# A change to a kernel

A Trainium2 kernel in Tile for eight cores. Each change is traced through the code before it is run; then its result is given, and at the end why.

## The inputs

From the reference program:

~~~python
kernel_name = 'mk_macaron_d1_jaxref_r2_547caf'
~~~

The reference program's inputs, by name, type and shape, before any split over the cores:

~~~text
L0_attn_x: bfloat16 [2, 4096, 512]
L0_attn_Wq: bfloat16 [512, 512]
L0_attn_Wk: bfloat16 [512, 512]
L0_attn_Wv: bfloat16 [512, 512]
L0_attn_Wa: bfloat16 [512, 16]
L0_attn_ba: bfloat16 [16]
L0_attn_Wb: bfloat16 [512, 16]
L0_attn_bb: bfloat16 [16]
L0_attn_Wg: bfloat16 [512, 512]
L0_attn_Wo: bfloat16 [512, 512]
L0_attn_g_norm: bfloat16 [512]
L0_ffn_slot_init: bfloat16 [64, 512]
L0_ffn_slot_scale: bfloat16 [64, 1]
L0_ffn_w1: bfloat16 [256, 1024]
L0_ffn_b1: bfloat16 [256]
L0_ffn_w2: bfloat16 [64, 256]
L0_ffn_b2: bfloat16 [64]
L0_ffn_gru_wih: bfloat16 [1536, 512]
L0_ffn_gru_whh: bfloat16 [1536, 512]
L0_ffn_gru_bih: bfloat16 [1536]
L0_ffn_gru_bhh: bfloat16 [1536]
L0_ffn_wv: bfloat16 [512, 512]
L0_ffn_bv: bfloat16 [512]
L0_ffn_wo: bfloat16 [512, 512]
L0_ffn_bo: bfloat16 [512]
L0_ffn_tau: bfloat16 [1]
~~~

## The kernel

This version passes the check below. Parts that the changes do not touch are left out, as marked.

~~~python
from contextlib import ExitStack
import concourse.bass as bass
from concourse import mybir
from concourse.libnrt import ArmIdentity
from concourse.kernels.custom_comms.operand import get_peer_info
F32 = mybir.dt.float32
BF = mybir.dt.bfloat16
U32 = mybir.dt.uint32
AF = mybir.ActivationFunctionType
ALU = mybir.AluOpType
AX = mybir.AxisListType
GROUPS = [list(range(8))]
def input_shard_spec():
    return {"L0_attn_x": ("core_a", ("core_b", "hbm"), None)}
def c3(a):
    return a.rearrange("p (c t) -> p c t", t=32)
def v64(p):
    return p.rearrange("p (u n) -> p u n", n=64)
class K:
    def __init__(self, tc, ins, outs, es):
        self.tc, self.nc, self.ins, self.outs = tc, tc.nc, ins, outs
        self.const = es.enter_context(tc.sbuf_pool(name="const", bufs=1))
        self.rings = {r: es.enter_context(tc.psum_pool(name="ps_" + r, bufs=n))
                      for r, n in (("e", 2), ("n", 2), ("l", 2), ("c", 2))}
        self.turn = {"any": 0, "bg": 0}
        self.flip = 0
        self.wide = False
    def bank(self, ring, dt=F32):
        return self.rings[ring].tile([128, 512 if dt == F32 else 1024], dt, name="b_" + ring, tag="b_" + ring)
    def any(self, dt=F32):
        self.turn["any"] += 1
        return self.bank(("e", "n", "l", "c")[self.turn["any"] % 4] if self.wide else ("n", "l")[self.turn["any"] % 2], dt)
    def early(self, dt=F32):
        self.turn["bg"] += 1
        return self.bank(("e", "c")[self.turn["bg"] % 2], dt)
    def ev(self, out, in_, eng=None):
        nc = self.nc
        if eng is None:
            self.flip ^= 1
            eng = "a" if self.flip else "v"
        if eng == "a":
            nc.scalar.copy(out, in_)
        else:
            nc.vector.tensor_copy(out, in_)
    def load(self, pool, name, shape, src, eng=None):
        t = pool.tile(shape, BF, name=name)
        (eng or self.nc.sync).dma_start(out=t[:], in_=src)
        return t
    def loads(self, xp, tmp, ffa):
        nc, c, I = self.nc, self.const, self.ins
        A = lambda n: I["L0_attn_" + n]
        W = lambda n: I["L0_ffn_" + n]
        row = lambda a: a.rearrange("(a n) -> a n", a=1)
        self.xb = xp.tile([128, 8, 512], BF, name="xb")
# ... lines 55 to 59 left out
        def raw(name, w, rows, eng=None):
            pr = min(rows, 128)
            self.raw[name] = self.load(tmp, "raw_" + name, [pr, rows // pr, w.shape[1]], w.rearrange("(a p) c -> p a c", p=pr), eng)
# ... lines 63 to 66 left out
        self.vec = tmp.tile([34, 128], BF, name="vec")
# ... lines 68 to 74 left out
        def attn(names):
            for n in names:
                setattr(self, "w" + n, self.load(c, "w" + n, [128, 4, 512], A("W" + n).rearrange("(k p) n -> p k n", p=128)))
# ... lines 78 to 83 left out
        wab = tmp.tile([128, 2, 4, 16], BF, name="wabr")
# ... lines 85 to 87 left out
        self.wab = c.tile([128, 4, 128], BF, name="wab")
        nc.gpsimd.memset(self.wab[:], 0.0)
        bab = tmp.tile([128, 1], BF, name="babb")
# ... lines 91 to 94 left out
        self.bab = c.tile([128, 1], F32, name="bab")
        nc.gpsimd.tensor_copy(self.bab[:], bab[:])
    def constants(self, tmp):
        nc, c = self.nc, self.const
        def eye(name, dt, v):
            t = c.tile([128, 128], dt, name=name)
            nc.gpsimd.memset(t[:], 0.0)
            nc.gpsimd.affine_select(out=t[:], in_=t[:], compare_op=ALU.not_equal, fill=v,
                                    base=0, pattern=[[-1, 128]], channel_multiplier=1)
            return t
        self.ident = eye("ident", BF, 1.0)
        self.identf = eye("identf", F32, 1.0)
        self.ones = c.tile([128, 128], BF, name="ones")
# ... lines 108 to 111 left out
        self.warm = c.tile([128, 2], F32, name="warm")
        nc.vector.memset(self.warm[:], 0.0)
        self.set_gelu()
    def set_gelu(self):
        return self.nc.scalar.activation(self.warm[:, 1:2], self.warm[:, 0:1], AF.Gelu)
    def set_exp(self, after):
        self.nc.scalar.activation(self.warm[:, 1:2], after, AF.Exp)
    def spin(self, after, n):
        pw = self.bank("e")
        for _ in range(n):
            self.nc.tensor.matmul(pw[:], self.ones[:], after, start=True, stop=True)
    def constants2(self, tmp):
        nc, c = self.nc, self.const
        self.cv = c.tile([128, 1], F32, name="cv")
        for j, v in enumerate((-0.5, 0.0, 0.5, -0.5)):
            nc.gpsimd.memset(self.cv[32 * j:32 * j + 32, :], v)
        self.i32 = c.tile([128, 32], BF, name="i32")
        self.U = c.tile([128, 4, 128], BF, name="U")
        nc.gpsimd.memset(self.U[:], 0.0)
        m = tmp.tile([128, 2, 128], F32, name="mtmp")
# ... lines 132 to 144 left out
        self.sel = c.tile([64, 4, 4, 32], BF, name="sel")
        nc.gpsimd.memset(self.sel[:], 0.0)
        self.XH = [c.tile([128, 1024], BF, name=f"XH{e}") for e in range(2)]
        def hot(out, pat, base):
            nc.gpsimd.affine_select(out=out, in_=out, compare_op=ALU.not_equal, fill=1.0, base=base, pattern=pat, channel_multiplier=1)
# ... lines 150 to 159 left out
        self.ssel = c.tile([128, 2, 4, 128], BF, name="ssel")
# ... lines 161 to 166 left out
        self.perm = c.tile([128, 4, 8, 4], F32, name="perm")
# ... lines 168 to 173 left out
        fl = tmp.tile([128, 8, 4], F32, name="fl")
# ... lines 175 to 179 left out
        self.flags = c.tile([128, 4], F32, name="flags")
        nc.gpsimd.tensor_copy(self.flags[:], fl[:, bass.ds(self.pid, 1), :].rearrange("p a b -> p (a b)"))
        self.NI = c.tile([128, 2, 128], BF, name="NI")
        un = tmp.tile([128, 4], F32, name="un")
# ... lines 184 to 186 left out
    def transpose_w(self, pool, name, rows, kts, eng=None):
# ... lines 188 to 190 left out
        dst = pool.tile([128, len(kts), rows], BF, name="T_" + name)
# ... lines 192 to 199 left out
    def weights_front(self, tmp):
        nc, c = self.nc, self.const
        raw = self.raw["w1"]
        self.w1T = c.tile([128, 4, 256], BF, name="w1T")
        w1s = tmp.tile([128, 4, 256], BF, name="w1s")
# ... lines 205 to 210 left out
        self.w2T = c.tile([128, 2, 64], BF, name="w2T")
# ... lines 212 to 215 left out
        hs = tmp.tile([64, 512], F32, name="hs")
# ... lines 217 to 220 left out
        self.hsT = c.tile([128, 4, 64], F32, name="hsT")
        nc.scalar.copy(self.hsT[:].rearrange("p a b -> p (a b)"), pt[:, :256])
        self.hsb = tmp.tile([128, 4, 64], BF, name="hsb")
        nc.gpsimd.tensor_copy(self.hsb[:], self.hsT[:])
        sm = tmp.tile([128, 4], F32, name="sm")
        nc.vector.tensor_reduce(sm[:], self.hsT[:], axis=AX.X, op=ALU.add)
        smb = tmp.tile([128, 4], BF, name="smb")
# ... lines 228 to 230 left out
        self.bs = c.tile([128, 34], F32, name="bs")
        nc.scalar.copy(self.bs[:], pv[:, :34])
        self.hb = c.tile([128, 2], F32, name="hb")
# ... lines 234 to 238 left out
        self.its = c.tile([128, 1], F32, name="its")
# ... lines 240 to 242 left out
    def weights_gru(self, tmp, mine):
        nc = self.nc
        whhT = self.transpose_w(tmp, "whh", 384, range(4), "a")
        p = self.early()
        pv = p[:, :192].rearrange("p (a b) -> p a b", b=64)
        for m in range(3):
            for k in range(4):
                nc.tensor.matmul(pv[:, m, :], whhT[:, k, m * 128:(m + 1) * 128], self.hsb[:, k, :], start=k == 0, stop=k == 3)
        nc.scalar.copy(mine[:], p[:, :192])
    def weights_ih(self, ffa):
        self.wihT = self.transpose_w(ffa, "wih", 1536, range(4), "a")
    def weights_c(self, tmp):
        nc, c, bs, woT = self.nc, self.const, self.bs, self.woT
        bvb = tmp.tile([128, 4], BF, name="bvb")
        nc.vector.tensor_copy(bvb[:], bs[:, 26:30])
        p = self.early()
        for m in range(4):
            nc.tensor.matmul(p[0:1, :], bvb[:, m:m + 1], woT[:, m, :], start=m == 0, stop=False)
        nc.tensor.matmul(p[0:1, :], self.ones[0:1, 0:1], self.bo[:], start=False, stop=True)
        self.crow = c.tile([1, 512], BF, name="crow")
        nc.scalar.mul(self.crow[:], p[0:1, :], 0.5)
    def split_x(self, w, x):
        nc = self.nc
        self.xh = w.tile([128, 4, 512], BF, name="xh")
        for t in range(1, 8, 2):
            nc.gpsimd.tensor_copy(self.xh[:, t // 2, :], x[:, t, :])
    def got_gh(self, tmp, ffa, every):
        nc, bs = self.nc, self.bs
        self.gh = ffa.tile([128, 12, 64], F32, name="gh")
        self.bh = tmp.tile([128, 12], F32, name="bh")
        nc.vector.tensor_add(self.bh[:, 0:8], bs[:, 2:10], bs[:, 14:22])
        nc.vector.tensor_copy(self.bh[:, 8:12], bs[:, 22:26])
        b0 = (self.pid // 4) * 4
        src = every[:, bass.ds(b0, 4), :].rearrange("p q (i s) -> p q i s", i=3)
        bh = self.bh[:].rearrange("p (q i) -> p q i", i=3).unsqueeze(3).to_broadcast([128, 4, 3, 64])
        nc.vector.tensor_tensor(self.gh[:].rearrange("p (q i) s -> p q i s", i=3), src, bh, op=ALU.add)
        nc.vector.tensor_scalar_mul(self.gh[:, 8:12], self.gh[:, 8:12], 0.5)
    def weights_z(self, tmp, ffa):
# ... lines 281 to 283 left out
        self.zw = ffa.tile([128, 4, 512], BF, name="zw")
# ... lines 285 to 293 left out
    def rsqrt(self, w, name, out, v, pool=False, mul=1.0):
        en, shp = self.nc.gpsimd if pool else self.nc.vector, list(v.shape)
        y = w.tile(shp, F32, name=f"rq_y{name}")
        t = w.tile(shp, F32, name=f"rq_t{name}")
# ... lines 298 to 311 left out
    def ln_bn(self, w, x, hf):
        nc = self.nc
        st = w.tile([128, 4, 6], F32, name=f"st{hf}")
        mv = w.tile([128, 4, 2], F32, name=f"mv{hf}")
        for i in range(4):
            nc.vector.bn_stats(st[:, i, :], x[:, hf * 4 + i, :])
            nc.vector.bn_aggr(mv[:, i, :], st[:, i, :])
        return mv[:, :, 0], mv[:, :, 1]
    def ln_stats(self, w, tag, hf, pool=False):
        nc = self.nc
        s1, s2 = self.s1[:, 4 * hf:4 * hf + 4], self.s2[:, 4 * hf:4 * hf + 4]
        me = w.tile([128, 4], F32, name="me" + tag)
        sq = w.tile([128, 4], F32, name="sq" + tag)
        va = w.tile([128, 4], F32, name="va" + tag)
        rs = w.tile([128, 4], F32, name="rs" + tag)
        nm = w.tile([128, 4], F32, name="nm" + tag)
# ... lines 328 to 342 left out
    def sumsq(self, w, x, s2):
        junk = w.tile([128, 512], BF, name="junk")
        self.lastsq = self.nc.scalar.activation(junk[:], x, AF.Square, accum_out=s2).ins
    def ln_vals(self, w, tag, mean, var):
        nc = self.nc
        rs = w.tile([128, 4], F32, name="rs" + tag)
        nm = w.tile([128, 4], F32, name="nm" + tag)
        nc.vector.tensor_scalar(nm[:], var, 0.0, 1e-5, op0=ALU.max, op1=ALU.add)
        self.rsqrt(w, "ln" + tag, rs[:], nm[:])
        nc.vector.scalar_tensor_tensor(out=nm[:], in0=mean, scalar=-1.0, in1=rs[:], op0=ALU.mult, op1=ALU.mult)
        return rs, nm
# ... lines 354 to 368 left out
    def front_begin(self, w):
        self.fw = w
        self.xn = w.tile([128, 8, 512], BF, name="xn")
        self.hT = w.tile([128, 2, 1024], BF, name="hT")
        self.m8 = w.tile([128, 8, 8], F32, name="m8")
        self.lr = w.tile([128, 8, 64], F32, name="lrx")
        self.ex = w.tile([128, 8, 64], F32, name="ex")
        self.al = w.tile([128, 8, 64], BF, name="al")
        self.smx = w.tile([128, 8], F32, name="smx")
        self.alT = w.tile([64, 1024], BF, name="alT")
# ... lines 379 to 423 left out
    def gather(self, cc, i, out, src):
        cc.remote_dma_broadcast_einops(out, src, remote_sem=cc.sems[i], repeat="R p f -> S p R f")
    def gru_init(self):
        nc, gh = self.nc, self.gh
        self.gp = [self.any()[:, :256].rearrange("p (a b) -> p a b", b=64) for _ in range(3)]
        for pv, m0 in zip(self.gp, (0, 4, 8)):
            if m0 < 8:
                nc.tensor.matmul(pv, self.identf[:], gh[:, m0:m0 + 4, :], start=True, stop=False, skip_group_check=True)
            else:
                for i in range(4):
                    last = nc.tensor.matmul(pv[:, i, :], self.binr[0:1, i * 128:(i + 1) * 128], self.ones[0:1, :64], start=i == 0, stop=False, skip_group_check=True)
        self.ginit = last.ins
    def ffn_back(self, w, x, xout, every, half=None, late=None):
        nc = self.nc
        b0 = (self.pid // 4) * 4
        s2 = w.tile([128, 2, 320], F32, name="s2")
        nc.vector.tensor_add(s2[:], every[:, bass.ds(b0, 2), 0:320], every[:, bass.ds(b0 + 2, 2), 0:320])
        gi = w.tile([128, 5, 64], F32, name="gi")
# ... lines 442 to 444 left out
        gib = w.tile([128, 4, 64], BF, name="gib")
# ... lines 446 to 459 left out
        r = w.tile([128, 4, 64], F32, name="rgru")
        n = w.tile([128, 4, 64], F32, name="ngru")
        zz = w.tile([128, 4, 64], F32, name="zgru")
# ... lines 463 to 467 left out
        d = w.tile([128, 4, 64], F32, name="dgru")
        nc.vector.scalar_tensor_tensor(out=d[:], in0=zz[:], scalar=1.0, in1=self.hsT[:], op0=ALU.add, op1=ALU.mult)
        nc.vector.scalar_tensor_tensor(out=n[:], in0=zz[:], scalar=-1.0, in1=n[:], op0=ALU.add, op1=ALU.mult)
        hn = w.tile([128, 4, 64], BF, name="hn")
# ... lines 472 to 475 left out
        last = nc.tensor.matmul(p[:64, :], self.ones[0:1, :64], self.crow[:], start=False, stop=True)
        with self.tc.issue_after(last.ins):
            self.spin(self.zw[:, 0, :], 3)
        z = w.tile([64, 512], BF, name="z")
        nc.scalar.copy(z[:, 0:256], p[:64, 0:256])
        nc.vector.tensor_copy(z[:, 256:512], p[:64, 256:512])
        for t in range(8):
            p = self.any()
            lm = nc.tensor.matmul(p[:], self.alT[:, t * 128:(t + 1) * 128], z[:], start=True, stop=half is not None or t % 2 == 0)
            if half is None and t % 2:
                nc.tensor.matmul(p[:], self.ident[:], self.xh[:, t // 2, :], start=False, stop=True)
                nc.scalar.copy(xout[:, t, :], p[:])
            elif half is None:
                nc.vector.tensor_add(xout[:, t, :], p[:], x[:, t, :])
            else:
                nc.vector.scalar_tensor_tensor(out=xout[:, t, :], in0=p[:], scalar=1.0, in1=x[:, t, :], op0=ALU.mult, op1=ALU.add,
                                               accum_out=self.s1[:, t:t + 1])
                self.sumsq(w, xout[:, t, :], self.s2[:, t:t + 1])
        if half is not None:
            with self.tc.issue_after(lm.ins):
                self.spin(self.zw[:, 0, :], 5)
            half()
    def q4(self, out, lhsT, rhs, start=True, stop=True):
        for j in range(4):
            s = slice(32 * j, 32 * j + 32)
            r = self.nc.tensor.matmul(out[s], lhsT[s], rhs[s], start=start, stop=stop, tile_position=(32 * j, 32 * j), skip_group_check=True)
        return r
    def bd(self, dst, src, eng="v"):
        nc = self.nc
        for j in range(4):
            s = slice(32 * j, 32 * j + 32)
            if eng == "v" or eng == "va" and j < 2:
                nc.vector.tensor_copy(dst[s, :, s], src[s])
            elif eng in ("a", "va"):
                nc.scalar.copy(dst[s, :, s], src[s])
            elif eng == "d":
                nc.sync.dma_start(out=dst[s, :, s], in_=src[s])
            else:
                self.lastbd = nc.gpsimd.tensor_copy(dst[s, :, s].bitcast(U32), src[s].bitcast(U32)).ins
    def prep_scratch(self, hf):
        t = [self.YQ[g][:, e, :].bitcast(F32) for g in ((3, 2) if hf else (1, 0)) for e in range(2)]
        self.scr[hf] = t
    def prep_proj(self, hf):
        nc, mm, sc, xT = self.nc, self.nc.tensor.matmul, self.sc, self.xT
        lr = self.scr[hf][0]
        tok = slice(hf * 512, hf * 512 + 512)
        KQ = [self.kq.tile([128, 2, 512], BF, name="kq", tag="kq") for g in range(4)]
        self.KQ[hf] = KQ
        sqs = []
        def norms(g):
            for e in range(2):
                mm(pss[:], self.ssel[:, e, g, :], sqs[2 * g + e][:], start=g == 0 and e == 0, stop=g == 3 and e == 1)
        for g in range(4):
            for e, wt in ((0, self.wk), (1, self.wq)):
                p = self.bank("c" if hf else ("n", "l", "e")[len(sqs) % 3])
                for k in range(4):
                    mm(p[:], wt[:, k, g * 128:(g + 1) * 128], xT[:, k, tok], start=k == 0, stop=k == 3)
                sq = sc.tile([128, 512], BF, name="sq", bufs=4)
                if e == 0:
                    nc.scalar.copy(KQ[g][:, e, :], p[:])
                    nc.vector.tensor_mul(sq[:], KQ[g][:, e, :], KQ[g][:, e, :])
                else:
                    nc.vector.tensor_copy(KQ[g][:, e, :], p[:])
                    nc.scalar.square(sq[:], p[:])
                sqs.append(sq)
            if g == 0:
                pss = self.bank("l" if hf else "c")
            else:
                norms(g - 1)
            if g < 3:
                yield 0
        norms(3)
        nc.vector.tensor_scalar_max(lr, pss[:], 1e-24)
        yield 0
    def prep_sig(self, hf):
        nc, mm, xT = self.nc, self.nc.tensor.matmul, self.xT
        lr, ls, t1, lc = self.scr[hf]
        tok = slice(hf * 512, hf * 512 + 512)
        pz = self.bank("c")
        for k in range(4):
            mm(pz[:], self.wab[:, k, :], xT[:, k, tok], start=k == 0, stop=k == 3)
        nc.scalar.activation(t1, pz[:], AF.Abs, bias=self.bab[:])
        nc.vector.tensor_scalar(ls, pz[:], self.bab[:], 0.0, op0=ALU.add, op1=ALU.min)
        nc.scalar.activation(t1, t1, AF.Exp, scale=-1.0)
    def prep_log(self, hf):
        nc = self.nc
        lr, ls, t1, lc = self.scr[hf]
        nc.scalar.activation(t1, t1, AF.Ln, bias=1.0)
    def prep_scan(self, hf):
        nc = self.nc
        lr, ls, t1, lc = self.scr[hf]
        nc.vector.tensor_sub(ls, ls, t1)
        nc.vector.tensor_tensor_scan(lc, self.rst[:].rearrange("p a b -> p (a b)"), ls, 0.0, op0=ALU.mult, op1=ALU.add)
        nc.gpsimd.tensor_copy(t1[0:16], ls[32:48])
        nc.gpsimd.tensor_copy(t1[32:48], ls[32:48])
        nc.gpsimd.tensor_copy(t1[64:128], lc[64:128])
        nc.vector.tensor_sub(t1[0:16], t1[0:16], ls[0:16])
        nc.vector.tensor_add(t1[0:16], t1[0:16], lc[0:16])
    def prep_fin(self, hf):
        nc, mm = self.nc, self.nc.tensor.matmul
        XH, AR = self.XH, self.AR
        lr, ls, t1, lc = self.scr[hf]
        tm = t1
        tok = slice(hf * 512, hf * 512 + 512)
        nc.scalar.activation(lr, lr, AF.Ln)
        self.set_exp(lr[:, 0:1])
        nc.gpsimd.tensor_copy(c3(AR[96:112]), c3(lc[96:112])[:, :, 31:32].to_broadcast([16, 16, 32]))
        nc.vector.scalar_tensor_tensor(out=AR[0:96], in0=lr[0:96], scalar=self.cv[0:96], in1=tm[0:96], op0=ALU.mult, op1=ALU.add)
        nc.vector.tensor_copy(XH[0][0:16, tok], AR[0:16])
        nc.vector.tensor_sub(XH[0][32:48, tok], AR[0:16], XH[0][0:16, tok])
        nc.vector.scalar_tensor_tensor(out=lc[0:16], in0=lr[96:112], scalar=-0.5, in1=tm[96:112], op0=ALU.mult, op1=ALU.add)
        nc.gpsimd.tensor_copy(XH[1][0:16, tok], lc[0:16])
        nc.gpsimd.tensor_sub(XH[1][32:48, tok], lc[0:16], XH[1][0:16, tok])
        pf = self.bank("c")
        mm(pf[:], self.perm[:].rearrange("p a b c -> p (a b c)"), AR[:], start=True, stop=True)
        ROW = ls.rearrange("p (c r) -> p c r", r=32)
        nc.vector.transpose(ls, pf[:])
        FX, U, L = self.FX[hf], self.U, self.L[hf]
        Y = ROW[:, :, 8:12].rearrange("p c g -> p g c")
        nc.vector.tensor_scalar_mul(U[:, :, 16:32], Y, -1.0)
        nc.vector.scalar_tensor_tensor(out=U[:, :, 48:64], in0=Y, scalar=-1.0, in1=U[:, :, 16:32], op0=ALU.mult, op1=ALU.subtract)
        pt = self.bank("c", BF)
        for g in range(4):
            nc.tensor.transpose(pt[:, g * 128:(g + 1) * 128], U[:, g, :], self.ident[:])
        nc.scalar.copy(L[:].rearrange("p g n -> p (g n)"), pt[:, :512])
        nc.vector.tensor_sub(ROW[:, :, 8:12], ROW[:, :, 12:16], ROW[:, :, 8:12])
        nc.scalar.activation(FX[:], ROW[:, :, 0:16], AF.Exp)
        nc.vector.tensor_scalar_mul(FX[:, :, 0:4], FX[:, :, 0:4], -1.0)
    def block(self, bi, g, hf):
        nc, mm, bp = self.nc, self.nc.tensor.matmul, self.bp
        KQ = self.KQ[hf][g]
        FX, L = self.FX[hf], self.L[hf]
        tok = slice(hf * 512, hf * 512 + 512)
        xT, XH = self.xT, self.XH
        tr = nc.vector.transpose
        par = bi % 2
        nr = f"n{bi % 4}"
        NCZ = self.NCZ[bi % 3]
        bc = lambda a: FX[:, :, 4 * a + g:4 * a + g + 1].to_broadcast([128, 16, 32])
        KB = self.newbd("k", c3(KQ[:, 0, :]), "d")
        KR = bp.tile([128, 16, 32], BF, name="KR", bufs=1)
        tr(KR[:].rearrange("p c t -> p (c t)"), KQ[:, 0, :])
        D = bp.tile([128, 16, 64], BF, name="D", bufs=1)
        for e in range(2):
            p = self.bank("e")
            kr = 96 if e == 0 else 128
            mm(p[:], L[0:kr, g, :], XH[e][0:kr, tok], start=True, stop=True)
            nc.scalar.activation(D[:, :, 32 * e:32 * e + 32], c3(p[:]), AF.Exp)
        yield 0
        NT = bp.tile([128, 16, 32], BF, name="NT", bufs=1)
        KP = bp.tile([128, 16, 64], BF, name="KP", bufs=5)
        RHS = bp.tile([128, 16, 64], BF, name="RHS", bufs=4)
        nc.gpsimd.tensor_mul(RHS[:, :, 0:32], KR[:], bc(0))
        nc.gpsimd.tensor_mul(KP[:, :, 0:32], KR[:], bc(2))
        for b in range(2):
            p = self.bank("e")
            pv = v64(p[:])
            us8 = slice(8 * b, 8 * b + 8)
            for u in range(8):
                t0 = (8 * b + u) * 32
                mm(pv[:, u, :].rearrange("p (a b) -> p a b", a=2), KB[:, 8 * b + u, :], KQ[:, :, t0:t0 + 32], start=True, stop=True)
            nc.vector.scalar_tensor_tensor(out=NT[:, us8], in0=pv[:, :, 0:32], scalar=-1.0, in1=D[:, us8, 0:32], op0=ALU.mult, op1=ALU.mult)
            nc.vector.tensor_mul(KP[:, us8, 32:64], pv[:, :, 32:64], D[:, us8, 32:64])
        NB = self.newbd(nr, NT[:], "v")
        LN = bp.tile([128, 16, 64], BF, name="LP1", bufs=4)
        tr(LN[:, :, 32:64], NT[:])
        yield 0
        p = self.bank("e")
        for k in range(4):
            mm(p[:], self.wv[:, k, g * 128:(g + 1) * 128], xT[:, k, tok], start=k == 0, stop=k == 3)
        VT = bp.tile([128, 512], BF, name="VT", bufs=1)
        nc.scalar.copy(VT[:], p[:])
        p = self.bank("e")
        mm(p[:], self.sel[:, g].rearrange("p a b -> p (a b)"), XH[1][0:64, tok], start=True, stop=True)
        AQ = bp.tile([128, 512], BF, name="AQ", bufs=1)
        nc.scalar.activation(AQ[:], p[:], AF.Exp)
        IQ = bp.tile([128, 16, 64], BF, name="IQ", bufs=4)
        VR = bp.tile([128, 16, 32], BF, name="VR", bufs=1)
        tr(VR[:].rearrange("p c t -> p (c t)"), VT[:])
        nc.gpsimd.tensor_mul(IQ[:, :, 0:32], self.i32[:].unsqueeze(1).to_broadcast([128, 16, 32]), bc(3))
        yield 0
        for lev in range(5):
            lo = 0 if lev < 4 else 32
            if lev == 0:
                p = self.bank("n")
                pv = c3(p[:])
                for u in range(16):
                    mm(pv[:, u, :], NB[:, u, :], LN[:, u, 32:64], start=True, stop=True)
                nc.scalar.copy(LN[:, :, 0:32], pv)
            for b in range(2 if lev else 0):
                us8 = slice(b * 8, b * 8 + 8)
                p = self.bank("n")
                pv = v64(p[:])
                for u in range(8):
                    mm(pv[:, u, lo:64], NB[:, 8 * b + u, :], LN[:, 8 * b + u, lo:64], start=u == 0, stop=False, skip_group_check=True)
                if lev == 1:
                    mm(pv[:, :, 32:64], self.ident[:], LN[:, us8, 0:32], start=False, stop=False, skip_group_check=True)
                    mm(pv[:, :, 32:64], self.ident[:], self.i32[:].unsqueeze(1).to_broadcast([128, 8, 32]), start=False, stop=False, skip_group_check=True)
                mm(pv[:, :, 32:64], self.ident[:], LN[:, us8, 32:64], start=False, stop=True, skip_group_check=True)
                nc.scalar.copy(LN[:, us8, lo:64], pv[:, :, lo:64])
            yield 0
            NT2 = bp.tile([128, 16, 32], BF, name="NT2", bufs=4)
            tr(NT2[:], LN[:, :, lo:lo + 32])
            if lev < 4:
                NB = self.newbd(nr, NT2[:], "v" if lev == 1 else "p")
            if lev == 0:
                with self.tc.issue_after(self.lastbd):
                    nc.gpsimd.tensor_mul(RHS[:, :, 32:64], VR[:], bc(1))
                    nc.gpsimd.tensor_mul(IQ[:, :, 32:64], c3(KQ[:, 1, :]), c3(AQ[:]))
            yield 0
        WU = bp.tile([128, 16, 64], BF, name="WU", bufs=3)
        for b in range(2):
            p = self.bank("l")
            pv = v64(p[:])
            for u in range(8):
                self.q4(pv[:, u, :], NT2[:, 8 * b + u, :], RHS[:, 8 * b + u, :])
            nc.scalar.copy(WU[:, 8 * b:8 * b + 8], pv)
        WB = self.newbd("w", WU[:, :, 0:32], "v")
        yield 0
        MQ = bp.tile([128, 16, 64], BF, name="MQ", bufs=3)
        NY = bp.tile([128, 16, 64], BF, name="NY", bufs=3)
        for b in range(2):
            us8 = slice(b * 8, b * 8 + 8)
            p = self.bank("l")
            pv = v64(p[:])
            for u in range(8):
                mm(pv[:, u, :], WB[:, 8 * b + u, :], KP[:, 8 * b + u, :], start=u == 0, stop=False, skip_group_check=True)
            mm(pv, self.ident[:], IQ[:, us8, :], start=False, stop=True, skip_group_check=True)
            nc.scalar.copy(MQ[:, us8], pv)
        MB = self.newbd("m", MQ[:, :, 0:32], "v")
        yield 0
        for b in range(2):
            p = self.bank("l")
            pv = v64(p[:])
            for u in range(8):
                self.q4(pv[:, u, :], WU[:, 8 * b + u, 32:64], KP[:, 8 * b + u, :])
            nc.scalar.copy(NY[:, 8 * b:8 * b + 8], pv)
        tr(NCZ[:, :, 0:32], NY[:, :, 0:32])
        R = bp.tile([128, 16, 64], BF, name="R", bufs=3)
        Rf = self.Rf[g]
        if hf == 0:
            nc.gpsimd.memset(R[:, 0, 0:32], 0.0)
            nc.gpsimd.tensor_copy(R[:, 0, 32:64], self.i32[:])
        else:
            nc.gpsimd.tensor_copy(R[:, 0, :], Rf[:])
        yield 0
        for c in range(16):
            if c % 8 == 0:
                pc = v64(self.bank("c")[:])
            dst = R[:, c + 1, :] if c < 15 else Rf[:]
            if bi % 2:
                self.chain = mm(pc[:, c % 8, :], MB[:, c, :], R[:, c, :], start=True, stop=True).ins
                nc.vector.tensor_add(dst, pc[:, c % 8, :], NCZ[:, c, :])
            else:
                mm(pc[:, c % 8, :], MB[:, c, :], R[:, c, :], start=True, stop=False, skip_group_check=True)
                mm(pc[:, c % 8, 0:32], self.ident[:], NCZ[:, c, 0:32], start=False, stop=True, skip_group_check=True)
                nc.scalar.copy(dst, pc[:, c % 8, :])
            if c % 4 == 3:
                yield 0
        if hf == 1:
            nc.vector.tensor_copy(self.fin[:, g, 0:32], Rf[:, 0:32])
            tr(self.fin[:, g, 32:64], Rf[:, 32:64])
        RB = self.newbd("r", R[:, :, 0:32], "d" if bi < 6 else "a")
        PB = self.newbd("r", R[:, :, 32:64], "d" if bi < 6 else "p")
        for _ in range(3 if bi < 6 else 0):
            yield 0
        for e, B in ((0, RB), (1, PB)):
            p = self.bank("l")
            pv = c3(p[:])
            for u in range(16):
                mm(pv[:, u, :], B[:, u, :], MQ[:, u, 32:64], start=u == 0 or e == 1, stop=e == 1, skip_group_check=True)
            if e == 0:
                mm(pv, self.ident[:], NY[:, :, 32:64], start=False, stop=True, skip_group_check=True)
            nc.scalar.copy(self.YQ[g][:, e, tok], p[:])
    def pipeline(self):
        order = [(g, hf) for hf in range(2) for g in range(4)]
        live, tick = [], 0
        starts = [3 * i for i in range(8)]
        def second():
            yield from self.prep_proj(1)
            self.prep_scan(1)
            yield 0
            self.prep_fin(1)
        prep1 = second()
        while order or live:
            if order and tick == starts[0]:
                starts.pop(0)
                g, hf = order.pop(0)
                live.append(self.block(self.bi, g, hf))
                self.bi += 1
            if tick:
                next(prep1, 1)
            live = [b for b in live if next(b, 1) != 1]
            tick += 1
    def newbd(self, role, src, eng):
        lst = self.BD[role]
        b = lst[self.cnt.get(role, 0) % len(lst)]
        self.cnt[role] = self.cnt.get(role, 0) + 1
        self.bd(b, src, eng)
        return b
    def attn(self, ap):
        nc, tc, mm = self.nc, self.tc, self.nc.tensor.matmul
        self.kq = ap
        self.kq = self.es2.enter_context(tc.sbuf_pool(name="kq", bufs=8))
        self.YQ = [ap.tile([128, 2, 1024], BF, name=f"yq{g}") for g in range(4)]
        self.fin = ap.tile([128, 4, 64], BF, name="fin")
        self.SB = ap.tile([128, 4, 32], BF, name="SB")
        self.rsy = ap.tile([128, 8], F32, name="rsy")
        self.FX = [ap.tile([128, 16, 16], F32, name=f"FX{i}") for i in range(2)]
        self.L = [ap.tile([128, 4, 128], BF, name=f"L{i}") for i in range(2)]
        self.Rf = [ap.tile([128, 64], BF, name=f"Rf{g}") for g in range(4)]
        GT = []
        with tc.sbuf_pool(name="blk", bufs=2) as bp, tc.sbuf_pool(name="scal", bufs=1) as sc:
            self.bp, self.sc = bp, sc
            self.AR = sc.tile([128, 512], F32, name="AR")
            nc.gpsimd.memset(self.AR[:], 0.0)
            self.rst = sc.tile([128, 16, 32], BF, name="rst")
            nc.gpsimd.memset(self.rst[:], 1.0)
            nc.gpsimd.memset(self.rst[:, :, 0:1], 0.0)
            self.KQ = {}
            self.scr = {}
            for hf in range(2):
                self.prep_scratch(hf)
            for hf in range(2):
                self.prep_sig(hf)
            for hf in range(2):
                self.prep_log(hf)
            self.prep_scan(0)
            self.BD, self.cnt, self.bi = {}, {}, 0
            roles = (("k", 1), ("n0", 1), ("n1", 1), ("n2", 1), ("n3", 1), ("w", 1), ("m", 2), ("r", 2))
            for role, n in roles:
                self.BD[role] = [bp.tile([128, 16, 128], BF, name=f"bd{role}{i}", bufs=1) for i in range(n)]
            zero = lambda role: [nc.gpsimd.memset(b[:].bitcast(U32), 0) for b in self.BD[role]]
            zero("k")
            for _ in self.prep_proj(0):
                pass
            self.spin(self.KQ[0][3][:, 1, :], 9)
            self.prep_fin(0)
            for role, n in roles[1:]:
                zero(role)
            self.NCZ = [bp.tile([128, 16, 64], BF, name=f"NCZ{i}", bufs=1) for i in range(3)]
            for t in self.NCZ:
                nc.gpsimd.memset(t[:].bitcast(U32), 0)
            self.pipeline()
            for g in range(4):
                G = self.kq.tile([128, 2, 512], BF, name="gt", tag="kq")
                GT.append(G)
                for hf in range(2):
                    p = self.bank("e")[:]
                    for k in range(4):
                        mm(p, self.wg[:, k, g * 128:(g + 1) * 128], self.xT[:, k, hf * 512:(hf + 1) * 512], start=k == 0, stop=k == 3)
                    th = bp.tile([128, 512], BF, name="th", bufs=1)
                    nc.scalar.activation(th[:], p, AF.Tanh, scale=0.5)
                    nc.vector.scalar_tensor_tensor(out=G[:, hf, :], in0=th[:], scalar=1.0, in1=p, op0=ALU.add, op1=ALU.mult)
            self.exchange(ap, sc)
        return GT
    def exchange(self, ap, pp):
        nc, tc, mm = self.nc, self.tc, self.nc.tensor.matmul
        flat = lambda b, n: b[:, 0:n, :].rearrange("p a b -> p (a b)")
        eva = flat(self.BD["k"][0], 16).rearrange("p (r f) -> p r f", r=8)
        mb = flat(self.BD["n0"][0], 6).rearrange("p (q g n) -> p q g n", q=3, n=64)
        with tc.issue_after(self.chain):
            self.spin(self.YQ[0][:, 0, 0:512], 6)
        with tc.collective(replica_groups=GROUPS, shared_outs=[eva], sems=1) as cc:
            (recv,) = cc.sems
            cc.remote_dma_broadcast_einops(eva, self.fin[:].rearrange("p a b -> p (a b)"), remote_sem=recv, repeat="R p f -> S p R f")
            cc.wait_inc(recv, 16, acquire=[eva])
        for q in (1, 0, 2):
            nc.vector.tensor_scalar_mul(mb[:, q:q + 1].rearrange("p a g n -> p a (g n)"), eva[:, bass.ds((self.pid // 4) * 4 + q, 1), :], self.flags[:, q:q + 1])
        S = mb[:, 0, :, 0:32]
        for q in range(1, 3):
            p = self.bank("n")
            pv = p[:, :128].rearrange("p (g n) -> p g n", g=4)
            mm(pv, self.NI[:, q - 1, :], S, start=True, stop=False, skip_group_check=True)
            mm(pv, self.ident[:], mb[:, q, :, 0:32], start=False, stop=False, skip_group_check=True)
            for g in range(4):
                last = self.q4(pv[:, g, :], mb[:, q, g, 32:64], S[:, g, :], False, g == 3)
            if q == 1:
                Sb = pp.tile([128, 4, 32], BF, name="Sb")
                nc.vector.tensor_copy(Sb[:], pv)
                S = Sb[:]
                with tc.issue_after(last.ins):
                    self.spin(self.YQ[0][:, 0, 0:512], 2)
            else:
                with tc.issue_after(last.ins):
                    self.spin(self.YQ[0][:, 0, 0:512], 3)
                nc.vector.tensor_copy(self.SB[:], pv)
    def post_y(self, pp, GT, hf):
        nc, mm, YQ, SB = self.nc, self.nc.tensor.matmul, self.YQ, self.SB
        tok = slice(hf * 512, hf * 512 + 512)
        Z, ysq = [], []
        for g in range(4):
            p = self.any()
            mm(p[:], self.ident[:], YQ[g][:, 0, tok], start=True, stop=False, skip_group_check=True)
            self.q4(p, SB[:, g, :], YQ[g][:, 1, tok], False, True)
            y2 = pp.tile([128, 512], BF, name=f"ysq{hf}{g}")
            z = pp.tile([128, 512], BF, name=f"z{hf}{g}")
            nc.scalar.square(y2[:], p[:])
            if hf:
                yb = pp.tile([128, 512], BF, name="yb", bufs=2)
                nc.scalar.copy(yb[:], p[:])
                nc.gpsimd.tensor_mul(z[:], yb[:], GT[g][:, hf, :])
            else:
                nc.vector.tensor_mul(z[:], p[:], GT[g][:, hf, :])
            Z.append(z)
            ysq.append(y2)
        pss = self.any()
        for i in range(4):
            for g in range(4):
                mm(pss[:, i:i + 1], ysq[g][:, i * 128:(i + 1) * 128], self.ones[:, 0:1], start=g == 0, stop=g == 3)
        vh = pp.tile([128, 4], F32, name=f"vh{hf}")
        nc.vector.tensor_scalar(vh[:], pss[:, 0:4], 1.0 / 512, 1e-5, op0=ALU.mult, op1=ALU.add)
        self.rsqrt(pp, f"po{hf}", self.rsy[:, hf * 4:hf * 4 + 4], vh[:])
        return Z
    def post_o(self, pp, Z, x, hf):
        nc, mm = self.nc, self.nc.tensor.matmul
        for i in range(4):
            t = hf * 4 + i
            p = self.any()
            for g in range(4):
                self.polast = mm(p[:], Z[g][:, i * 128:(i + 1) * 128], self.wo[:, g, :], start=g == 0, stop=g == 3).ins
            nc.vector.scalar_tensor_tensor(out=x[:, t, :], in0=p[:], scalar=self.rsy[:, t:t + 1], in1=x[:, t, :], op0=ALU.mult, op1=ALU.add,
                                           accum_out=self.s1[:, t:t + 1])
            self.sumsq(pp, x[:, t, :], self.s2[:, t:t + 1])
    def run(self):
        nc, tc = self.nc, self.tc
        self.xT = self.const.tile([128, 4, 1024], BF, name="xT")
        self.s1 = self.const.tile([128, 8], F32, name="s1")
        self.s2 = self.const.tile([128, 8], F32, name="s2a")
        xd = tc.dram_tile([128, 4096], F32, name="xspill")
        wd = tc.dram_tile([128, 6144], BF, name="wihspill")
        zd = tc.dram_tile([128, 2048], BF, name="zwspill")
        gd = tc.dram_tile([128, 768], F32, name="ghspill")
        with tc.sbuf_pool(name="xp", bufs=1) as xp:
            with tc.sbuf_pool(name="ffa", bufs=1) as ffa:
                with tc.sbuf_pool(name="tmp", bufs=1) as tmp, tc.sbuf_pool(name="work", bufs=1) as work:
                    self.pid = nc.partition_id()
                    self.constants(tmp)
                    self.loads(xp, tmp, ffa)
                    mine = work.tile([128, 320], BF, name="mine")
                    mineg = work.tile([128, 192], BF, name="mineg")
                    every = work.tile([128, 8, 320], BF, name="every")
                    everyg = work.tile([128, 8, 192], BF, name="everyg")
                    self.front_begin(work)
                    mv = [self.ln_bn(work, self.xb, hf) for hf in range(2)]
                    self.ln_apply("a0", self.xb, 0, *self.ln_vals(work, "a0", *mv[0]), self.xn, self.xT)
                    self.weights_front(tmp)
                    self.ln_apply("a1", self.xb, 1, *self.ln_vals(work, "a1", *mv[1]), self.xn, self.xT)
                    self.front_half(0)
                    self.front_half(1)
                    with tc.collective(replica_groups=GROUPS, shared_outs=[every[:], everyg[:]], sems=2) as cc:
                        self.weights_gru(tmp, mineg)
                        self.gather(cc, 0, everyg[:], mineg[:])
                        self.front_end(mine)
                        self.gather(cc, 1, every[:], mine[:])
                        self.weights_ih(ffa)
                        cc.wait_inc(cc.sems[0], 16, acquire=[everyg[:]])
                        self.got_gh(tmp, ffa, everyg)
                        self.gru_init()
                        self.weights_z(tmp, ffa)
                        cc.wait_inc(cc.sems[1], 16, acquire=[every[:]])
                    self.constants2(tmp)
                    x = xp.tile([128, 8, 512], F32, name="xf")
                    def ln2():
                        st = [self.ln_stats(work, f"b{hf}", hf, hf == 0) for hf in range(2)]
                        for hf in range(2):
                            self.ln_apply(f"b{hf}", x, hf, *st[hf], self.xn, self.xT)
                    self.ffn_back(work, self.xb, x, every, ln2, lambda: self.weights_c(tmp))
                nc.sync.dma_start(out=wd, in_=self.wihT[:].rearrange("p a b -> p (a b)"))
                nc.sync.dma_start(out=zd, in_=self.zw[:].rearrange("p a b -> p (a b)"))
                nc.sync.dma_start(out=gd, in_=self.gh[:].rearrange("p a b -> p (a b)"))
            nc.sync.dma_start(out=xd, in_=x[:].rearrange("p a b -> p (a b)"))
        with tc.sbuf_pool(name="attnp", bufs=1) as ap, ExitStack() as self.es2:
            GT = self.attn(ap)
            with tc.sbuf_pool(name="ffb", bufs=1) as ffb:
                x = ffb.tile([128, 8, 512], F32, name="xr")
                self.wihT = ffb.tile([128, 4, 1536], BF, name="wihT2")
                self.zw = ffb.tile([128, 4, 512], BF, name="zw2")
                self.gh = ffb.tile([128, 12, 64], F32, name="gh2")
# ... lines 955 to 959 left out
                xo = ffb.tile([128, 8, 512], BF, name="xo")
                self.wide = True
                with tc.sbuf_pool(name="work2", bufs=1) as work:
                    self.front_begin(work)
                    mine = work.tile([128, 320], BF, name="mine2")
                    every = work.tile([128, 8, 320], BF, name="every2")
                    with tc.sbuf_pool(name="post", bufs=1) as pp:
                        Z = [self.post_y(pp, GT, hf) for hf in range(2)]
# ... lines 968 to 988 left out
    def output(self, xo, body):
        nc, tc = self.nc, self.tc
        with tc.sbuf_pool(name="fin", bufs=1) as fp:
            npc = 4
            more = [None] + [fp.tile([128, 7, 2, 512], BF, name=f"allx{k}") for k in range(1, npc)]
# ... lines 994 to 1020 left out
def kernel(tc, ins, outs):
    with ExitStack() as es:
        K(tc, ins, outs, es).run()
~~~

## The check

Each version is built for the chip and then run in the instruction-level simulator with its race detector on. The run must end, and the outputs must be finite and agree with the reference within bounds. A version can fail by a data race, a semaphore race, a deadlock, NaN or inf, wrong values, a read of memory that it has not written, or a refusal by the build. The simulator fills memory that was never written with NaN and refuses most reads of bytes that still belong to an earlier tile. Tile gives a tile its slot at its first write; tiles of one tag take their slots in the order in which the code first writes them, while other ready work may be reordered; a deadlock over slots is found when the kernel is built.

## Change 1, to the kernel above

~~~diff
--- before.py
+++ after.py
@@ -673,7 +673,6 @@
                     mm(pv[:, :, 32:64], self.ident[:], self.i32[:].unsqueeze(1).to_broadcast([128, 8, 32]), start=False, stop=False, skip_group_check=True)
                 mm(pv[:, :, 32:64], self.ident[:], LN[:, us8, 32:64], start=False, stop=True, skip_group_check=True)
                 nc.scalar.copy(LN[:, us8, lo:64], pv[:, :, lo:64])
-            yield 0
             NT2 = bp.tile([128, 16, 32], BF, name="NT2", bufs=4)
             tr(NT2[:], LN[:, :, lo:lo + 32])
             if lev < 4:
@@ -750,7 +749,7 @@
     def pipeline(self):
         order = [(g, hf) for hf in range(2) for g in range(4)]
         live, tick = [], 0
-        starts = [3 * i for i in range(8)]
+        starts = [2 * i for i in range(8)]
         def second():
             yield from self.prep_proj(1)
             self.prep_scan(1)
~~~

### Trace

1. Hunk 1 removes the `yield 0` between the level matmuls and `NT2 = bp.tile(...)` in `block`. Each of five levels now yields once, so every later stage runs five ticks earlier relative to its block's start. It touches the lifetimes of tags `LP1`, `NT2`, `RHS`, `KP`, `IQ`, `WU`, `MQ`, `NY`, `R`, and the shared buffers `BD[...]` and `NCZ`.
Hunk 2 changes `starts` from `3 * i` to `2 * i`: blocks start at ticks 0, 2, ..., 14. No shape or operand changes.

2. Stage numbers (yields passed since the start).
Before: levels 3..12, WU/WB 13, MQ/MB 14, NY/R 15, chain 16..19, RB/PB 20, final Y matmuls 23 for `bi < 6`.
After: `KB` 0, NT/KP/RHS/LN 1, IQ 2, levels 3..7, WU/WB 8, MQ/MB 9, NY/NCZ/R 10, chain 11..14, RB/PB 15, final Y 18 for `bi < 6`, and 15 for `bi` 6 and 7.
Within a tick, `live` runs older blocks first. Block i runs stage s at tick 2i+s.

3. Does the level work outlive its slots?
`LP1` (4): written at 1, last read at 7; block i+4 writes at relative tick 9. `RHS` (4): 1 to 8, next at 9. `KP` (5): 1 to 10, next at 11. `IQ` (4): 2 to 9, next at 10.
`NT2` (4): the level-4 tile lives from 7 to 8. At tick 2i+7 two younger blocks take one each, at levels 2 and 0, and block i reads first at the next tick.
All of these close.

4. Are the single `BD` buffers safe?
`k` is written at 0 and read at 1; the next block writes at 2. `n{bi % 4}` runs 1 to 7, reuse at 9. `w` runs 8 to 9, next at 10. `NCZ[bi % 3]` runs 10 to 14, reuse at 16. These close.

5. Is `m`, with two buffers, safe? `newbd` picks `cnt % 2`, so blocks 0 and 2 share one. Block 0 writes `MB` at tick 9 and reads `MB[:, c, :]` at ticks 11..14. Block 2 writes it at 4+9 = 13, after block 0's c = 8..11.
At tick 14, block 0's c = 12..15 therefore multiplies by block 2's matrix. Before, the write fell at 6+14 = 20, after the last read at 19. This gives finite wrong values, in program order itself.

6. Is `r` safe? RB and PB of one block take both buffers. Block 0 writes them at 15 and reads them at 18; block 1 writes at 2+15 = 17. Before, block 1 wrote at 23, after block 0 read in the same tick. This is another overwrite giving wrong values.

7. Is `MQ`, `bufs=3`, safe? Block 0's `MQ` is written at tick 9, and its last read is `MQ[:, u, 32:64]` in the final loop at tick 18. Block 3's `MQ` is first written at 6+9 = 15. Blocks 1 and 2 took the other slots at 11 and 13, and their final reads come at 20 and 22, so no slot is free.
Before, block 3 wrote at 9+14 = 23, when block 0, the older, had already issued its final reads.

8. Can block 0's final reads be scheduled ahead to release the slot? They need `p = self.bank("l")`. Ring `l` has two slots, and tiles of tag `b_l` are first written in code order.
At tick 15, block 3 takes two `l` banks in `for b in range(2)`. Each is emptied only by `nc.scalar.copy(MQ[:, us8], pv)` into the tile that has no slot. Both banks stay held, and block 0's final bank comes later in tag order.
The cycle: block 3's MQ copy waits for block 0's MQ release; that waits for the final matmuls; those wait for an `l` bank; the banks wait for block 3's MQ copy. Reordering other ready work cannot break it.

9. Remaining places. `NY` (3) has the same pattern: read at 18, reused at 16. `WU` (3) runs 8 to 10, next at 14. `R` (3) runs 10 to 15, next at 16.
Ring `c`: at tick 13 blocks 0 and 1 hold one bank each, and each is freed before tick 15's next request.
`second()` runs over ticks 1..6, and block 4 starts at 8, so `KQ[1]`, `FX[1]` and `L[1]` exist. Its scratch in `YQ[3]` and `YQ[2]` is done long before tick 22. These close.

10. Weighing: the overwrites of `m` and `r` would give wrong values if the kernel ran. The slot cycle over `MQ` and ring `l` follows from code order on every schedule and is met at build time, before any value is computed. The left-out lines do not enter it. The forecast is a deadlock found when the kernel is built.

Verdict before the run: it deadlocks (chance of passing: 2 in 100).

### Result

The version deadlocked.

~~~text
concourse.bass_interp.DeadlockException: Deadlock detected!
Tile MQ_3306 (needed by I-3318, InstTensorCopy from kernel.py::703) is waiting for a slot of tag 'MQ' (without tag= or offset=, a tile's tag is its name) of pool 'blk' (bufs=3); all of that tag's slots are held by MQ_2093, MQ_2478, MQ_2884.
Tile R_3947 (needed by I-3948, InstTensorCopy from kernel.py::719) is waiting for a slot of tag 'R' (without tag= or offset=, a tile's tag is its name) of pool 'blk' (bufs=3); all of that tag's slots are held by R_2698, R_3112, R_3534.
Tile b_l_3465 (needed by I-3466, InstMatmult from kernel.py::501) is waiting for a slot of tag 'b_l' (without tag= or offset=, a tile's tag is its name) of pool 'ps_l' (bufs=2); all of that tag's slots are held by b_l_3308, b_l_3319.
If the tiles on a line above must be live at the same time, raise bufs= for their tag or give some of them another tag.
Core 0, ins I-3330, InstTensorCopy from kernel.py::508 deadlocked waiting for instruction I-3329, InstTensorCopy from kernel.py::703 to complete in instruction I-3330
Core 0, ins I-3330, InstTensorCopy from kernel.py::508 deadlocked waiting for instruction I-3318, InstTensorCopy from kernel.py::703 to complete in instruction I-3330
Core 0, ins I-3445, InstMatmult from kernel.py::726 deadlocked waiting for instruction I-3330, InstTensorCopy from kernel.py::508 to complete in instruction I-3445
Core 0, ins I-3445, InstMatmult from kernel.py::72
~~~

## Trying a fix

Steps 7 and 8 found this fault: MQ_3306 is block 3's, and b_l_3465 waits behind b_l_3308 and b_l_3319. The three-yield delay sets it off. Steps 5 and 6 found the `m` and `r` overwrites hidden behind it. Role `n` can give `m` a buffer.

~~~diff
--- before.py
+++ after.py
@@ -610,5 +610,5 @@
         tr = nc.vector.transpose
         par = bi % 2
-        nr = f"n{bi % 4}"
+        nr = f"n{bi % 3}"
         NCZ = self.NCZ[bi % 3]
         bc = lambda a: FX[:, :, 4 * a + g:4 * a + g + 1].to_broadcast([128, 16, 32])
@@ -737,6 +737,4 @@
         RB = self.newbd("r", R[:, :, 0:32], "d" if bi < 6 else "a")
         PB = self.newbd("r", R[:, :, 32:64], "d" if bi < 6 else "p")
-        for _ in range(3 if bi < 6 else 0):
-            yield 0
         for e, B in ((0, RB), (1, PB)):
             p = self.bank("l")
@@ -802,5 +800,5 @@
             self.prep_scan(0)
             self.BD, self.cnt, self.bi = {}, {}, 0
-            roles = (("k", 1), ("n0", 1), ("n1", 1), ("n2", 1), ("n3", 1), ("w", 1), ("m", 2), ("r", 2))
+            roles = (("k", 1), ("n0", 1), ("n1", 1), ("n2", 1), ("w", 1), ("m", 3), ("r", 2))
             for role, n in roles:
                 self.BD[role] = [bp.tile([128, 16, 128], BF, name=f"bd{role}{i}", bufs=1) for i in range(n)]
~~~

Final reads move to stage 15. Block i+3 takes `MQ` at relative tick 15, after the older block, and `NY` at 16; `r` is rewritten at 17. Three `m` buffers are reused at 15, after the last read at 14. Three `n` buffers are reused at 7, again behind the older block's last read. Ten BD buffers remain, so space is unchanged. The remaining risk is a tight count or a left-out use of `n3`. Chance of passing: 88 in 100.

The patched version passed the check.

The run confirms that the three edits together remove the deadlock and that the outputs agree. It tests no hunk alone and was not made on a chip. The patch cures the fault but gives up the three ticks between the RB/PB copies and their reads, and the fourth `n` buffer. Keeping the delay would need five `MQ`, four `NY` and four `r` buffers. "The three-yield delay sets it off" is false: `starts = [2 * i for i in range(8)]` does. The `m` overwrite was not simply "hidden behind it": its reuse is among the printed waits.

## Why change 1 failed

Tile gives out slots at first write, in code order within a tag, so the tick order of `pipeline` decides: with three slots, block i+3's first write of `MQ` waits for block i's last read. Before the change both fell in one tick, and `live` runs the older block first. Hunk 1 moves write and read alike, so the span from `MQ`'s first write to its last read stays nine ticks. A start spacing of two ticks moves the write ahead of the read, and later tiles of ring `l` cannot overtake the stalled ones.

On a chip. The build stops while the instructions are being ordered, so no program exists and nothing reaches a chip.

The trace in hindsight. Steps 7 and 8 decided it, and they hold. The trace left `m` and `r` outside the cycle: by step 5's arithmetic for blocks 1 and 3, the `m` reuse is the wait of I-3445 for I-3330, and it closes through `r`, whose copies for block 1 need that chain and precede block 0's final reads of the same buffers. Step 9's `R` count holds in code order; that jam, likely block 4's, follows from block 1's stalled chain. The wrong values forecast in steps 5 and 6 were not run. The patched version lacks both overwrites: block 3, which now reuses block 0's `m` buffer, writes it at tick 15, after the read at 14, and block 1 writes `r` at 17, after block 0's final reads at 15. No step rested on left-out lines.

To carry over. When the start spacing of interleaved generator blocks shrinks, recompute for each rotating tag and shared buffer the last-read stage of block i against the first-write tick of the block that reuses it, and follow a full tag into the PSUM ring that its writer holds.
